# Attention phase schedule: new slots for the second feed-forward half and the first-half denominators, and a later first-half weighing on the Pool queue

A Trainium2 kernel in raw Bass, reviewed for correctness before it was run.

## The reference

~~~python
import numpy as np
import jax
import jax.numpy as jnp
def _softmax(x, axis=-1):
    return jax.nn.softmax(x, axis=axis)
def _gelu(x):
    return jax.nn.gelu(x, approximate=True)
def _silu(x):
    return jax.nn.silu(x)
def _sigmoid(x):
    return jax.nn.sigmoid(x)
def _layernorm(x, axis=-1, eps=1e-05):
    m = jnp.mean(x, axis=axis, keepdims=True)
    v = jnp.var(x, axis=axis, keepdims=True)
    return (x - m) / jnp.sqrt(v + eps)
def _scatter_add(tgt, idx, src, axis=0):
    return tgt.at[idx].add(src)
def _segment_sum(src, seg, n):
    return jax.ops.segment_sum(src, seg, n)
kernel_name = 'mk_flamingo_gated_d1_seqx_r2_7afba2'
def setup_inputs(seed: int=0):
    np.random.seed(seed)
    _w = jnp.asarray
    def _rec_inputs():
        import jax
        import jax.numpy as jnp
        _rk = jax.random.key(seed)
        x = -0.0002928 + 1 * jax.random.normal(jax.random.fold_in(_rk, 1), (8, 512, 1024), jnp.float32)
        _lenS = 512 - jax.random.randint(jax.random.fold_in(_rk, 7), (8,), 0, max(1, 512 // 4) + 1, jnp.int32)
        _lenS2 = 512 - jax.random.randint(jax.random.fold_in(_rk, 8), (8,), 0, max(1, 512 // 4) + 1, jnp.int32)
        _ctx_2048P = jax.random.normal(jax.random.fold_in(_rk, 11), (8, 16, 1024), jnp.float32)
        _ctx_2048c = jax.random.dirichlet(jax.random.fold_in(_rk, 511), 0.3 * jnp.ones((16,), jnp.float32), (8, 512))
        _ctx_2048t = jnp.einsum('bsk,bkd->bsd', _ctx_2048c, _ctx_2048P)
        _ctx_2048t = _ctx_2048t * jax.lax.rsqrt(jnp.mean(jnp.square(_ctx_2048t)) + 1e-12) * 0.953939
        ctx_2048 = -1.39393e-06 + 0.999914 * (_ctx_2048t + 0.3 * jax.random.normal(jax.random.fold_in(_rk, 611), (8, 512, 1024), jnp.float32))
        _validS = jnp.arange(512)[None, :] < _lenS[:, None]
        _validS2 = jnp.arange(512)[None, :] < _lenS2[:, None]
        _causal = jnp.tril(jnp.ones((512, 512), dtype=bool))
        mask_Bx1x2048_fk1 = jnp.where(jnp.ones((8, 1, 1024), dtype=bool), 1.0, 0.0).astype(jnp.float32)
        _g = jax.random.normal(jax.random.fold_in(_rk, 9001), (2, 1), jnp.float32)
        _g = jnp.sign(_g) * jnp.maximum(jnp.abs(_g), 1.0) + (_g == 0) * 1.0
        g_xattn = _g[0]
        g_ffn = _g[1]
        return (x, ctx_2048, mask_Bx1x2048_fk1, g_xattn, g_ffn)
    x, ctx_2048, mask_Bx1x2048_fk1, g_xattn, g_ffn = _rec_inputs()
    def _L0_xattn_setup():
        import math
        import jax, jax.numpy as jnp
        import numpy as np
        SIZE = 512
        HEADS = 16
        HEAD_DIM = SIZE // HEADS
        B, T, S = (2, 1024, 1024)
        NEG = 1000000.0
        key = jax.random.key(seed)
        ks = jax.random.split(key, 10)
        target = jax.random.normal(ks[0], (B, SIZE, T), dtype=jnp.float32)
        source = jax.random.normal(ks[1], (B, SIZE, S), dtype=jnp.float32)
        target_mask = (jax.random.uniform(ks[2], (B, 1, T)) > 0.1).astype(jnp.float32)
        source_mask = (jax.random.uniform(ks[3], (B, 1, S)) > 0.1).astype(jnp.float32)
        scale = 1.0 / math.sqrt(SIZE)
        Wq = jax.random.normal(ks[4], (SIZE, SIZE), dtype=jnp.float32) * scale
        Wk = jax.random.normal(ks[5], (SIZE, SIZE), dtype=jnp.float32) * scale
        Wv = jax.random.normal(ks[6], (SIZE, SIZE), dtype=jnp.float32) * scale
        bq = jax.random.normal(ks[7], (SIZE,), dtype=jnp.float32) * 0.01
        bk = jax.random.normal(ks[8], (SIZE,), dtype=jnp.float32) * 0.01
        bv = jax.random.normal(ks[9], (SIZE,), dtype=jnp.float32) * 0.01
        return {'target': target, 'source': source, 'target_mask': target_mask, 'source_mask': source_mask, 'Wq': Wq, 'bq': bq, 'Wk': Wk, 'bk': bk, 'Wv': Wv, 'bv': bv}
    _L0_xattn_all = _L0_xattn_setup()
    _L0_xattn_in = {k: v for k, v in _L0_xattn_all.items() if k in ('Wq', 'bq', 'Wk', 'bk', 'Wv', 'bv')}
    del _L0_xattn_all
    def _L0_ffn_setup():
        import jax, jax.numpy as jnp
        import numpy as np
        FP8 = jnp.float8_e4m3fn
        key = jax.random.key(seed)
        k1, k2 = jax.random.split(key)
        input1 = jax.random.normal(k1, (2, 2048, 1024), dtype=jnp.float32)
        input2 = jax.random.normal(k2, (1024, 1024), dtype=jnp.float32)
        scale = jnp.array(0.5, dtype=jnp.float32)
        scale1 = jnp.array(0.5, dtype=jnp.float32)
        return {'input1': input1, 'input2': input2, 'scale': scale, 'scale1': scale1}
    _L0_ffn_all = _L0_ffn_setup()
    _L0_ffn_in = {k: v for k, v in _L0_ffn_all.items() if k in ('input2', 'scale', 'scale1')}
    del _L0_ffn_all
    return {'x': x, 'ctx_2048': ctx_2048, 'mask_Bx1x2048_fk1': mask_Bx1x2048_fk1, 'g_xattn': g_xattn, 'g_ffn': g_ffn, 'L0_xattn_Wq': _L0_xattn_in['Wq'], 'L0_xattn_bq': _L0_xattn_in['bq'], 'L0_xattn_Wk': _L0_xattn_in['Wk'], 'L0_xattn_bk': _L0_xattn_in['bk'], 'L0_xattn_Wv': _L0_xattn_in['Wv'], 'L0_xattn_bv': _L0_xattn_in['bv'], 'L0_ffn_input2': _L0_ffn_in['input2'], 'L0_ffn_scale': _L0_ffn_in['scale'], 'L0_ffn_scale1': _L0_ffn_in['scale1']}
def reference(x, ctx_2048, mask_Bx1x2048_fk1, g_xattn, g_ffn, L0_xattn_Wq, L0_xattn_bq, L0_xattn_Wk, L0_xattn_bk, L0_xattn_Wv, L0_xattn_bv, L0_ffn_input2, L0_ffn_scale, L0_ffn_scale1):
    import jax
    import jax.numpy as jnp
    def _L0_xattn_ref(target, source, target_mask, source_mask, Wq, bq, Wk, bk, Wv, bv):
        import math
        import jax, jax.numpy as jnp
        import numpy as np
        SIZE = 512
        HEADS = 16
        HEAD_DIM = SIZE // HEADS
        B, T, S = (2, 1024, 1024)
        NEG = 1000000.0
        b, _, t = target.shape
        s = source.shape[-1]
        q = jnp.einsum('oc,bct->bot', Wq, target) + bq[None, :, None]
        k = jnp.einsum('oc,bcs->bos', Wk, source) + bk[None, :, None]
        v = jnp.einsum('oc,bcs->bos', Wv, source) + bv[None, :, None]
        q = q.reshape(b, HEADS, HEAD_DIM, t)
        k = k.reshape(b, HEADS, HEAD_DIM, s)
        v = v.reshape(b, HEADS, HEAD_DIM, s)
        dot = jnp.einsum('bhdt,bhds->bhts', q, k) / math.sqrt(HEAD_DIM)
        mask = target_mask[:, :, :, None] * source_mask[:, :, None, :]
        dot = mask * dot - (1.0 - mask) * NEG
        amap = jax.nn.softmax(dot, axis=-1) * mask
        out = jnp.einsum('bhts,bhds->bhdt', amap, v)
        return out.reshape(b, HEADS * HEAD_DIM, t)
    def _L0_ffn_ref(input1, input2, scale, scale1):
        import jax, jax.numpy as jnp
        import numpy as np
        FP8 = jnp.float8_e4m3fn
        q1 = (input1 * scale).astype(FP8)
        q2 = (input2 * scale1).astype(FP8)
        d1 = q1.astype(jnp.float32) * (1.0 / scale)
        d2 = q2.astype(jnp.float32) * (1.0 / scale1)
        return jnp.einsum('bmk,kn->bmn', d1, d2)
    x = x + jnp.tanh(g_xattn[0]) * _L0_xattn_ref(_layernorm(x, axis=-1), ctx_2048, mask_Bx1x2048_fk1, mask_Bx1x2048_fk1, L0_xattn_Wq, L0_xattn_bq, L0_xattn_Wk, L0_xattn_bk, L0_xattn_Wv, L0_xattn_bv)
    x = x + jnp.tanh(g_ffn[0]) * _L0_ffn_ref(_layernorm(x, axis=-1), L0_ffn_input2, L0_ffn_scale, L0_ffn_scale1)
    return x
_drawn_inputs = setup_inputs
def setup_inputs(seed=0):
    import zlib
    import numpy as np
    out = dict(_drawn_inputs(seed))
    spreads = {}
    factors = {'L0_xattn_bq': 42.156, 'L0_xattn_bk': 200.0, 'L0_xattn_bv': 200.0}
    for name, (base, spread) in spreads.items():
        noise = np.random.default_rng([zlib.crc32(name.encode()), seed]).standard_normal(out[name].shape)
        drawn = base * np.exp(spread * noise) if base else spread * noise
        out[name] = jnp.asarray(drawn.astype(out[name].dtype))
    for name, factor in factors.items():
        out[name] = (out[name] * factor).astype(out[name].dtype)
    return out
~~~

## The kernel before

This version passed the check below.

Parts that the change does not touch are left out, as marked.

~~~python
from contextlib import ExitStack
import concourse.bass as bass
from concourse import mybir
ALU = mybir.AluOpType
ACT = mybir.ActivationFunctionType
AX = mybir.AxisListType.X
F32 = mybir.dt.float32
F32R = mybir.dt.float32r
BF16 = mybir.dt.bfloat16
U32 = mybir.dt.uint32
P = 128
HALF = 512
EPS = 1e-5
NEG_Q, NEG_K = 8000.0, 125.0
EXPONENT_BITS = 0x7F800000
F8_MIN_NORMAL = 2.0 ** -6
ROUND_TO_4_BITS = 1.5 * 2.0 ** 20
F8_OVERFLOW = 2.0 ** 120 / 1.8
def counted(value):
    return not isinstance(value, int) or value > 0
def flamingo_gated_layer(nc, x, ctx, mask, g_xattn, g_ffn, Wq, bq, Wk, bk, Wv, bv, W2, scale, scale1, out):
    B, C, T = x.shape
    S = ctx.shape[2]
    HEADS, D = 16, C // 16
    CB = C // P
    QH = P // D
    QUADS = C // P
    NQ = B * QUADS
    SJ = S // P
    TH = T // HALF
    TC = HALF // P
    KC = T // P
    INV_SQRT_D = 1.0 / float(D) ** 0.5
# ... lines 34 to 36 left out
    q_scr = nc.dram_tensor("q_scr", [2, B * C, T], F32, kind="Internal").ap()
    k_scr = nc.dram_tensor("k_scr", [2, B * C, S], F32, kind="Internal").ap()
    v_scr = nc.dram_tensor("v_scr", [NQ, S, P], F32, kind="Internal").ap()
    inv_scr = nc.dram_tensor("inv_scr", [TH, QH, HALF], F32, kind="Internal").ap()
    qx_scr = nc.dram_tensor("qx_scr", [2, B, T], F32, kind="Internal").ap()
    kx_scr = nc.dram_tensor("kx_scr", [4, B, S], F32, kind="Internal").ap()
    ctxs = ExitStack()
    with ctxs:
        def sem(name, stack=ctxs):
            return stack.enter_context(nc.semaphore(name))
        def sb(name, shape, dt, stack=ctxs):
            return stack.enter_context(nc.sbuf_tensor(name, shape, dt))
        def pb(name, shape, dt, stack=ctxs):
            return stack.enter_context(nc.psum_tensor(name, shape, dt))
# ... lines 51 to 71 left out
        STG = 4
# ... lines 73 to 202 left out
        with ExitStack() as at:
            NSLOT = 2 * SJ * QH
            KX, KS = 98, 100
            PR = 4
            XLEAD = 19
            NB3 = 3
            k_st, q_st = [], []
            for i in range(2):
                k_st.append(sb(f"k_st{i}", [P, QH, S], F32R, at))
                q_st.append(sb(f"q_st{i}", [P, TH, QH, HALF], F32R, at))
            probs = sb("probs", [P, PR, QH, HALF], F32, at)
            pair_sum = sb("pair_sum", [P, 2, QH, HALF], F32, at)
            o_raw = sb("o_raw", [P, TH, HALF], F32, at)
            den = sb("den", [P, HALF], F32, at)
            inv_b = sb("inv_b", [P, TH, HALF], F32, at)
            res = [sb(f"res{i}", [P, T], F32, at) for i in range(2)]
            y = sb("y", [P, T], F32, at)
            big = sb("big", [P, T], F32, at)
            y8 = sb("y8", [P, T], BF16, at)
            isnan = sb("isnan", [P, T], BF16, at)
            y8_t = sb("y8_t", [P, KC, P], BF16, at)
            v_t = [sb(f"v_t{i}", [P, SJ, P], F32, at) for i in range(2)]
            sums = [pair_sum[:, 0], pair_sum[:, 1], stage[:, :, :], stage_hi[:, :, :].bitcast(F32)]
            s_bank, o_bank, d_bank, x_bank = bank[0:3], bank[3], bank[4], bank[5:8]
            NB, NB_LAST = len(bank), 5
            GK = CB * 2
            GV = SJ
            G = 2 * GK + GV
            G_MAX = 12
            def slots_of_group(g):
                first = XLEAD + 4 * (g - G_MAX)
                return range(first, min(first + 4, NSLOT)) if g >= G_MAX else range(0)
            def bank_of_group(g, more):
                return bank[g % NB] if more else bank[g % NB_LAST]
            def first(b):
                return isinstance(b, int) and b == 0
            def w_bank(n, cb):
                return bank[(4, 4, 0)[n] + cb]
            def run_batches(eng, batch):
                batch(0, True)
                if B > 2:
                    with eng.Fori(1, B - 1) as b:
                        batch(b, True)
                batch(B - 1, False)
            STACK_DMAS = 4
            NORM_STEPS = 15
            def real(n):
                return not isinstance(n, int) or 0 <= n < NQ
            def loads_of_parity(m, p):
                return 8 * (m - p) + 16
            def maxima_at(n, k):
                return (n + 1, 1, k - XLEAD) if k >= XLEAD else (n, 0, k + NSLOT - XLEAD)
            def s_bank_of(n, k):
                return s_bank[(NSLOT * n + k) % NB3]
            F_JOBS = {23: "max1", 39: "ffn0", 51: "ffn1", 55: "max0"}
            DEN_AT = {35: 0, 47: 1, 59: 2}
            DEN_AFTER = {3: 3, 11: 4}
            NG, GROUPS_0 = 5, 2
            SUM_OF_GROUP = (1, 3, 6, 5, 7)
            GROUP_OF_SUM = {1: 0, 3: 1, 6: 2, 5: 3, 7: 4}
            MERGED = (0, 2, 4)
            JOBS = []
            for k in range(NSLOT):
                JOBS.append(("tile", k))
                if k in F_JOBS:
                    JOBS.append((F_JOBS[k], k))
            JOB_AT = {job: at_ for at_, job in enumerate(JOBS)}
            def x_bank_of(n, kind, k):
                return x_bank[(len(JOBS) * n + JOB_AT[kind, k]) % NB3]
            def quad_of_job(n, kind, k):
                if kind == "tile":
                    return maxima_at(n, k)[0]
                return {"ffn0": n - 2, "ffn1": n - 2, "max1": n, "max0": n + 1}[kind]
            def freed(n, kind, k):
                place, back = JOB_AT[kind, k], 0
                while True:
                    place -= NB3
                    if place < 0:
                        place, back = place + len(JOBS), back + 1
                    if back > 3:
                        return None, 0
                    was, slot = JOBS[place]
                    m = quad_of_job(n - back, was, slot)
                    if not real(m):
                        continue
                    if was == "tile":
                        return max_done, 2 * NSLOT * m + 2 * (maxima_at(0, slot)[2] + 1)
                    if was in ("ffn0", "ffn1"):
                        return ffn_added, 2 * m + (was == "ffn1") + 1
                    return max_copied, 2 * m + (was == "max1") + 1
            def tile_of_max(i):
                return i // 32, i % 16 // 4, i % 4, i % 32 // 16
            LAST = NQ - 1
            FFN_AT = (39, 51)
            def ordinary(m):
                return real(m) and m != LAST
            def run_periods(period):
                for n in range(NQ + 2):
                    period(n, n % 2)
            with nc.Block() as block:
                @block.gpsimd
                def _(pool):
                    def invert_std(b):
                        pool.wait_ge(ve_done, b + 1)
                        nc.gpsimd.tensor_tensor(rstd[:, :], ve[:, :], neg_half[:, :], ALU.pow).then_inc(rstd_done, 1)
                    def batch(b, more):
                        for e in range(2 * GK):
                            if e == GK and more:
                                invert_std(b + 1)
                            pool.wait_ge(qk_hi, b * 2 * GK + e + 1)
                            if counted(32 * (b * (2 * GK // STG) + e // STG)):
                                pool.wait_ge(qk_stored[e % STG], 32 * (b * (2 * GK // STG) + e // STG))
                            g = e if e < GK else e + GV
                            nc.gpsimd.tensor_tensor(stage_lo[:, e % STG], stage[:, g % STG], stage_hi[:, e % STG].bitcast(F32),
                                                    ALU.subtract).then_inc(qk_lo, 1)
                    def wait_stage_free():
                        for i in range(STG):
                            pool.wait_ge(v_stored[i], 16 * B * (GV // STG))
                            pool.wait_ge(qk_stored[i], 32 * B * (2 * GK // STG))
                    def wait_sum_free(n, r):
                        m, was = (n, r - 4) if r >= 4 else (n - 1, r + 4)
                        if m < 0:
                            return
                        if was in MERGED:
                            pool.wait_ge(merged[was // 2], 16 * (m + 1))
                        else:
                            pool.wait_ge(den_done, NG * m + GROUP_OF_SUM[was] + 1)
                    def mask_inverse(m, th):
                        pool.wait_ge(inv_done, 2 * (2 * m + th) + 1)
                        pool.wait_ge(gates_masked, m + 1)
                        nc.gpsimd.tensor_tensor(inv_c[:, :], inv_c[:, :], gtm_c[:, th], ALU.mult).then_inc(inv_done, 1)
                    def invert_std_2(m):
                        if m == LAST:
                            pool.wait_ge(last_done, 10)
                        else:
                            pool.wait_ge(norm_done, NORM_STEPS * m + 6)
                        nc.gpsimd.tensor_tensor(rs2[:, :], ve2[:, :], neg_half[:, 0:1], ALU.pow).then_inc(rs2_done, 1)
                    def add_pair(n, r):
                        a = 2 * r % PR
                        wait_sum_free(n, r)
                        for h in range(QH):
                            if (r, h) == (5, 1) and n > 0:
                                invert_std_2(n - 1)
                            pool.wait_ge(exp_done, NSLOT * n + 2 * QH * r + QH + h + 1)
                            nc.gpsimd.tensor_tensor(sums[r % 4][:, h], probs[:, a, h], probs[:, a + 1, h],
                                                    ALU.add).then_inc(pair_done, 1)
                    def merge(n, r):
                        pool.wait_ge(pair_done, QH * (SJ * n + r + 1))
                        pool.dma_start(sums[r % 4], sums[r % 4 - 1], accum_op=ALU.add).then_inc(merged[r // 2], 16)
                    def weigh(m, th):
                        pool.wait_ge(o_copied, 2 * m + th + 1)
                        pool.wait_ge(inv_spread[th], 16 * (m + 1))
                        if th == 0:
                            if m > 0:
                                pool.wait_ge(norm_done, NORM_STEPS * m)
                            done = half_weighed
                        else:
                            if m > 0:
                                pool.wait_ge(norm_done, NORM_STEPS * m)
                            done = norm_done
                        nc.gpsimd.tensor_tensor(y[:, th * HALF:(th + 1) * HALF], o_raw[:, th], inv_b[:, th],
                                                ALU.mult).then_inc(done, 1)
                    def add_residual(m, p):
                        pool.wait_ge(half_weighed, m + 1)
                        pool.wait_ge(norm_done, NORM_STEPS * m + 1)
                        pool.wait_ge(res_loaded[p], loads_of_parity(m, p))
                        nc.gpsimd.tensor_tensor(res[p][:, :], res[p][:, :], y[:, :], ALU.add).then_inc(norm_done, 1)
                    def period(n, p):
                        for r in range(SJ):
                            if n == 0 and r == 2:
                                wait_stage_free()
                            if real(n) and (n < LAST or r < SJ - 2):
                                add_pair(n, r)
                            if real(n) and r - 1 in MERGED:
                                merge(n, r)
                            if r == 2 and ordinary(n - 1):
                                mask_inverse(n - 1, 1)
                                weigh(n - 1, 0)
                            if r == 6 and ordinary(n):
                                mask_inverse(n, 0)
                            if r == 3 and ordinary(n - 1):
                                weigh(n - 1, 1)
                                add_residual(n - 1, 1 - p)
                            if n - 1 == LAST and r == 4:
                                invert_std_2(LAST)
                    pool.memset(ident_f[:, :], 0.0).then_inc(ident_done, 1)
                    pool.wait_ge(ident_done, 1)
                    pool.affine_select(out=ident_f[:, :], in_=ident_f[:, :], compare_op=ALU.not_equal, fill=1.0,
                                       base=0, pattern=[[-1, P]], channel_multiplier=1).then_inc(ident_done, 1)
                    pool.memset(ones[:, :], 1.0).then_inc(ident_done, 1)
                    pool.memset(neg_half[:, :], -0.5).then_inc(ident_done, 1)
                    nc.gpsimd.memset(max_hl[:, :].bitcast(F32), 0.0).then_inc(init_done, 1)
                    pool.wait_ge(ident_done, 4)
                    invert_std(0)
                    run_batches(pool, batch)
                    run_periods(period)
                @block.sync
                def _(sp):
                    def load_mask(b):
                        sp.dma_start(m_b[:, :], mask[b, 0, :].partition_broadcast(P)).then_inc(m_loaded, 16)
                    def batch(b, more):
                        if not more:
                            sp.wait_ge(clo_done, B * CB)
                            stack_k(0, 0)
                        for g in range(G):
                            if not more and g == 4:
                                sp.wait_ge(xlo_done, B * CB)
                                stack_q(0, 0, 0)
                                stack_q(0, 1, 0)
                            if not more and g == GK + GV:
                                sp.wait_ge(w2_done, B)
                                load_v(0, 0)
                            if not more and g == G - 4:
                                set_max(0, 0, 0)
                            if not more and g == G - 2:
                                sp.wait_ge(group_done, B * G)
                                stack_k(1, 1)
                                stack_q(1, 0, 1)
                            if g == GK and more:
                                sp.wait_ge(evacuated, b * G + GK)
                                load_mask(b + 1)
                            if GK <= g < GK + GV:
                                j = g - GK
                                sp.wait_ge(v_masked, b * GV + j + 1)
                                dst = v_scr[bass.ds(b * QUADS, QUADS), j * P:(j + 1) * P, :].rearrange("q s d -> s q d")
                                src = stage[:, g % STG].rearrange("p (q d) -> p q d", q=QUADS)
                                sp.dma_start(dst, src).then_inc(v_stored[g % STG], 16)
                                continue
                            to, gg, e = (k_scr, g, g) if g < GK else (q_scr, g - GK - GV, g - GV)
# ... lines 432 to 498 left out
                    def turn_last():
                        for h in range(2):
                            sp.wait_ge(last_done, 10 + F8_STEPS * (h + 1))
                            if h == 0:
                                sp.wait_ge(ffn_done, 2 * LAST)
                            sp.dma_start_transpose(y8_t[:, 4 * h:4 * h + 4, :], y8[:, h * HALF:(h + 1) * HALF]).then_inc(last_turned[h], 16)
                    def store_last(p):
                        for h in range(2):
                            s = slice(h * HALF, (h + 1) * HALF)
                            sp.wait_ge(ffn_added, 2 * LAST + h + 1)
                            sp.dma_start(out_rows[bass.ds(LAST * P, P), s], res[p][:, s]).then_inc(half_stored[h], 16)
                    def load_res(m, p):
                        if counted(16 * (m - 1)):
# ... lines 512 to 516 left out
                    def period(n, p):
                        if n > 0 and real(n + 1):
                            stack_k(n + 1, 1 - p)
                        if ordinary(n - 1):
                            move_den(n - 1, 1)
                            load_res(n - 1, 1 - p)
                        if real(n + 1):
                            stack_q(n + 1, 1, 1 - p)
                        if real(n):
                            set_max(n, 1, p)
                        if ordinary(n - 1):
                            move_inv(n - 1, 1)
                            spread_inv(n - 1, 1)
                        if ordinary(n - 2):
                            turn_y8(n - 2)
                        if real(n):
# ... lines 533 to 535 left out
                        if real(n) and real(n + 2):
                            stack_q(n + 2, 0, p)
                        if ordinary(n):
                            move_den(n, 0)
                        if ordinary(n - 2):
                            store(n - 2, p)
                        if real(n + 1):
                            set_max(n + 1, 0, 1 - p)
                        if ordinary(n):
                            move_inv(n, 0)
                            spread_inv(n, 0)
                        if n == LAST:
                            load_res(n, p)
                        if n - 2 == LAST:
                            turn_last()
                            store_last(p)
# ... lines 552 to 569 left out
                    run_periods(period)
                    sp.wait_ge(out_stored, 16 * LAST)
                    for i in range(2):
                        sp.wait_ge(half_stored[i], 16)
                @block.scalar
                def _(act):
# ... lines 576 to 666 left out
                            act.wait_ge(max_set, 16 * (2 * m + th))
                        nc.scalar.activation(max_rows[:, :], x_bank_of(n, f"max{th}", k)[0:2 * QH * TC, 0:P],
                                             ACT.Copy).then_inc(max_copied, 1)
                    def scale_rstd(m):
                        act.wait_ge(rs2_done, m + 1)
                        nc.scalar.activation(rss[:, :], scl[:, :], ACT.Copy, scale=rs2[:, 0:1]).then_inc(norm_done, 1)
                        act.wait_ge(norm_done, NORM_STEPS * m + 7)
                        nc.scalar.activation(nb2[:, :], mv2[:, 0:1], ACT.Copy, scale=rss[:, 1:2]).then_inc(norm_done, 1)
                    def normalize_last(m, p):
                        act.wait_ge(rs2_done, m + 1)
                        nc.scalar.activation(rss[:, :], scl[:, :], ACT.Copy, scale=rs2[:, 0:1]).then_inc(last_normed, 1)
                        act.wait_ge(last_normed, 1)
                        nc.scalar.activation(nb2[:, :], mv2[:, 0:1], ACT.Copy, scale=rss[:, 1:2]).then_inc(last_normed, 1)
                        act.wait_ge(last_normed, 2)
                        for h in range(2):
                            s = slice(h * HALF, (h + 1) * HALF)
                            nc.scalar.activation(y[:, s], res[p][:, s], ACT.Identity, bias=nb2[:, 0:1],
                                                 scale=rss[:, 0:1]).then_inc(last_normed, 1)
                    def normalize(m, p):
                        act.wait_ge(norm_done, NORM_STEPS * m + 8)
                        nc.scalar.activation(y[:, :], res[p][:, :], ACT.Identity, bias=nb2[:, 0:1],
                                             scale=rss[:, 0:1]).then_inc(norm_done, 1)
                    def mask_gates(m):
                        act.wait_ge(tm_loaded, 16 * TH * (m + 1))
                        if m == 0:
                            act.wait_ge(chain_done, 1)
                        if counted(4 * m):
                            act.wait_ge(inv_done, 4 * m)
                        nc.scalar.activation(gtm_c[:, :, :], tm_c[:, :, :], ACT.Copy, scale=g1[:, 0:1]).then_inc(gates_masked, 1)
                    def period(n, p):
                        for k in range(NSLOT):
                            if real(n):
                                exp(n, k)
                            if k == 46 and real(n):
                                mask_gates(n)
                            if k == 3 and ordinary(n - 1):
                                copy_o(n - 1, 1)
                            if k == 12 and ordinary(n - 1):
                                copy_den(n - 1, 1)
                            if k == 20 and real(n):
                                minus_high(n, 1)
                            if k == 52 and real(n + 1):
                                minus_high(n + 1, 0)
                            if k == 23 and real(n):
                                copy_max(n, n, 1, 23)
                            if k == 35 and real(n):
                                copy_o(n, 0)
                            if k == 48 and ordinary(n):
                                copy_den(n, 0)
                            if k == 50 and ordinary(n - 1):
                                scale_rstd(n - 1)
                            if k == 51 and ordinary(n - 1):
                                normalize(n - 1, 1 - p)
                            if k == 55 and real(n + 1):
                                copy_max(n, n + 1, 0, 55)
                        if n - 1 == LAST:
                            normalize_last(LAST, 1 - p)
                    for cb in range(CB):
                        act.dma_start(c_raw[:, cb], ctx[0, cb * P:(cb + 1) * P, :]).then_inc(c_loaded[cb], 16)
                    act.dma_start(bias_k[:, :], bk.rearrange("(a p) -> p a", p=P), allow_slow_non_contiguous=True).then_inc(bias_loaded, 16)
                    act.dma_start(bias_q[:, :], bq.rearrange("(a p) -> p a", p=P), allow_slow_non_contiguous=True).then_inc(bias_loaded, 16)
                    act.wait_ge(ident_done, 2)
                    nc.scalar.activation(neg_ident[:, :], ident_f[:, :], ACT.Copy, scale=-1.0).then_inc(ident_copied, 1)
                    split_ctx(0)
                    high_w(0)
                    run_batches(act, batch)
                    run_periods(period)
                @block.tensor
                def _(pe):
                    def turn_w(n):
                        pe.wait_ge(w_loaded[n], 16)
                        for cb in range(CB):
                            if n == 1:
                                pe.wait_ge(lo_done, cb + 1)
                            if n == 2:
                                pe.wait_ge(evacuated, cb + 1)
                            for ob in range(CB):
                                last = nc.tensor.transpose(w_bank(n, cb)[:, ob * P:(ob + 1) * P],
                                                           w_nat[:, n, ob, cb * P:(cb + 1) * P], ident_f[:, :])
                            last.then_inc(w_turned, 1)
                    def before_group(g):
                        if g == 0:
                            pe.wait_ge(lo_done, CB)
                        if g == 2:
                            turn_w(1)
                        if g == 3:
                            pe.wait_ge(m_copied, 1)
                        if g == 4:
                            pe.wait_ge(lo_done, 2 * CB)
                        if g == 6:
                            turn_w(2)
                        if g == GK:
                            pe.wait_ge(lo_done, 3 * CB)
                    def batch(b, more):
                        for g in range(G):
# ... lines 762 to 842 left out
                    def denominators_last(r):
                        pe.wait_ge(exp_done, NSLOT * LAST + 2 * QH * (r + 1))
                        if r == SJ - 2:
                            pe.wait_ge(last_inverse, 1)
# ... lines 847 to 851 left out
                    def ffn_last(n):
                        for part in range(2):
                            pe.wait_ge(last_turned[part], 16)
                            for half, at_ in ((0, FFN_AT[0]), (1, FFN_AT[1])):
                                if part == 0:
                                    wait_bank(n, f"ffn{half}", at_)
# ... lines 858 to 876 left out
                    def slot(n, p, k):
# ... lines 878 to 882 left out
                        if k % 4 == 3:
                            if k >= 7 and real(n):
                                times_v(n, p, (k - 7) // 4)
                            if k < 7 and real(n - 1):
                                times_v(n - 1, 1 - p, 15)
                        if k in DEN_AT and real(n):
                            if (n, DEN_AT[k]) == (LAST, NG - 3):
                                denominators_last(SJ - 2)
                            else:
                                denominators(n, DEN_AT[k])
                        if k in DEN_AFTER and real(n - 1):
                            if (n - 1, DEN_AFTER[k]) == (LAST, NG - 1):
                                denominators_last(SJ - 1)
                            else:
# ... lines 897 to 899 left out
                        if k == 55 and real(n + 1):
                            turn_max(n, k, n + 1, 0)
                        if k in FFN_AT and ordinary(n - 2):
                            ffn(n, k, n - 2, FFN_AT.index(k))
                    def period(n, p):
                        for k in range(NSLOT):
                            slot(n, p, k)
                        if n - 2 == LAST:
                            ffn_last(n)
                    pe.wait_ge(ident_done, 4)
# ... lines 910 to 916 left out
                def _(dve):
# ... lines 918 to 1067 left out
                    def low_max(m, th):
                        R = QH * TC
# ... lines 1070 to 1098 left out
                    def invert_last():
                        dve.wait_ge(den_done, NG * LAST + GROUPS_0)
                        dve.wait_ge(half_weighed, LAST)
                        nc.vector.reciprocal(inv_b[:, 0], d_bank[:, :]).then_inc(last_inverse, 1)
                        dve.wait_ge(last_inverse, 1)
# ... lines 1104 to 1111 left out
                        nc.vector.tensor_tensor(y[:, a], o_raw[:, 0], inv_b[:, 0], ALU.mult).then_inc(last_done, 1)
                        dve.wait_ge(last_done, 1)
                        dve.wait_ge(res_loaded[p], loads_of_parity(m, p))
                        nc.vector.tensor_tensor(x1[:, a], x1[:, a], y[:, a], ALU.add).then_inc(last_done, 1)
                        dve.wait_ge(last_done, 2)
                        nc.vector.bn_stats(st2[:, 0], x1[:, a]).then_inc(last_done, 1)
                        dve.wait_ge(pv_done, 2 * SJ * (m + 1))
                        nc.vector.scalar_tensor_tensor(y[:, b], o_bank[:, :], g1[:, 0:1], m_b[:, b], ALU.mult,
                                                       ALU.mult).then_inc(last_done, 1)
                        dve.wait_ge(den_done, NG * (m + 1))
                        nc.vector.reciprocal(inv_b[:, 1], d_bank[:, :]).then_inc(last_done, 1)
                        dve.wait_ge(last_done, 5)
                        nc.vector.tensor_tensor(y[:, b], y[:, b], inv_b[:, 1], ALU.mult).then_inc(last_done, 1)
                        dve.wait_ge(last_done, 6)
                        nc.vector.tensor_tensor(x1[:, b], x1[:, b], y[:, b], ALU.add).then_inc(last_done, 1)
                        dve.wait_ge(last_done, 7)
                        nc.vector.bn_stats(st2[:, 1], x1[:, b]).then_inc(last_done, 1)
                        dve.wait_ge(last_done, 8)
                        nc.vector.bn_aggr(mv2[:, :], st2[:, :, :]).then_inc(last_done, 1)
                        dve.wait_ge(last_done, 9)
                        dve.wait_ge(rs2_done, m)
                        nc.vector.tensor_scalar(ve2[:, :], mv2[:, 1:2], EPS, None, ALU.add).then_inc(last_done, 1)
                    def round_last(m):
                        for h in range(2):
                            s = slice(h * HALF, (h + 1) * HALF)
                            dve.wait_ge(last_normed, 3 + h)
                            for step in range(F8_STEPS):
                                dve.wait_ge(last_done, 10 + F8_STEPS * h + step)
                                if step == 3:
                                    dve.wait_ge(y8_turned, 16 * m)
                                f8_step(step, y[:, s], big[:, s], y8[:, s], isnan[:, s]).then_inc(last_done, 1)
                    NORM_AT = {43: (2, 3), 44: (4,), 45: (5,), 59: (9, 10)}
                    NORM_AT_2 = {3: (11,), 11: (12,), 27: (13, 14)}
                    def slot(n, p, k):
                        m, odd, i = maxima_at(n, k)
                        if real(m):
                            maximum(n, m, i, k)
                        if k == 19 and real(n):
                            split_max(n, 1)
                        if k == 51 and real(n + 1):
                            split_max(n + 1, 0)
                        if k == 22 and real(n):
                            low_max(n, 1)
                        if k == 54 and real(n + 1):
                            low_max(n + 1, 0)
                        if k == 19 and ordinary(n - 1):
                            invert(n - 1, 1)
                        if k == 55 and ordinary(n):
                            invert(n, 0)
                        if k == 49 and n == LAST:
                            invert_last()
                        if k in FFN_AT and real(n - 2):
                            add_ffn(n, n - 2, p, FFN_AT.index(k), k)
                        if ordinary(n - 1):
                            for step in NORM_AT.get(k, ()):
                                norm(n - 1, 1 - p, step)
                        if ordinary(n - 2):
                            for step in NORM_AT_2.get(k, ()):
                                norm(n - 2, p, step)
                    def period(n, p):
                        for k in range(NSLOT):
                            if n - 1 == LAST and k == 28:
                                finish_last(LAST, 1 - p)
                            slot(n, p, k)
                        if n - 1 == LAST:
                            round_last(LAST)
                    setup()
                    low_ctx(0)
                    low_w(0)
                    run_batches(dve, batch)
                    run_periods(period)
_INS = ['x', 'ctx_2048', 'mask_Bx1x2048_fk1', 'g_xattn', 'g_ffn', 'L0_xattn_Wq', 'L0_xattn_bq', 'L0_xattn_Wk',
        'L0_xattn_bk', 'L0_xattn_Wv', 'L0_xattn_bv', 'L0_ffn_input2', 'L0_ffn_scale', 'L0_ffn_scale1']
def kernel(**inputs):
    import numpy as _np
    import concourse.bacc as _bacc
    from concourse import mybir as _mybir
    from concourse.bass_utils import run_bass_kernel_spmd as _run
    nc = _bacc.Bacc("TRN2", target_bir_lowering=False, num_devices=1)
    arrays, args = {}, []
    for name in _INS:
        a = _np.ascontiguousarray(inputs[name])
        arrays[f"in_{name}_dram"] = a
        args.append(nc.dram_tensor(f"in_{name}_dram", a.shape, _mybir.dt.from_np(a.dtype), kind="ExternalInput").ap())
    shape = arrays["in_x_dram"].shape
    args.append(nc.dram_tensor("out_0_dram", shape, _mybir.dt.float32, kind="ExternalOutput").ap())
    flamingo_gated_layer(nc, *args)
    r = _run(nc, [arrays], core_ids=[0])
    return r.results[0]["out_0_dram"]
~~~

## The change

The change rebalances the 64-slot software pipeline of the attention and feed-forward phase. The second feed-forward half moves from slot 51 to 47, and the second denominator group of the first half moves from 47 to 51. The denominator copy, its inversion and the last quad's inversion move later to match. On the Pool queue the first-half weighing moves from step 2 to step 3, so that the pair sums of step 3 are not held up behind the previous quad's rounding steps.

~~~diff
--- before.py
+++ after.py
@@ -253,10 +253,10 @@
             def maxima_at(n, k):
                 return (n + 1, 1, k - XLEAD) if k >= XLEAD else (n, 0, k + NSLOT - XLEAD)
             def s_bank_of(n, k):
                 return s_bank[(NSLOT * n + k) % NB3]
-            F_JOBS = {23: "max1", 39: "ffn0", 51: "ffn1", 55: "max0"}
-            DEN_AT = {35: 0, 47: 1, 59: 2}
+            F_JOBS = {23: "max1", 39: "ffn0", 47: "ffn1", 55: "max0"}
+            DEN_AT = {35: 0, 51: 1, 59: 2}
             DEN_AFTER = {3: 3, 11: 4}
             NG, GROUPS_0 = 5, 2
             SUM_OF_GROUP = (1, 3, 6, 5, 7)
             GROUP_OF_SUM = {1: 0, 3: 1, 6: 2, 5: 3, 7: 4}
@@ -292,9 +292,9 @@
                     return max_copied, 2 * m + (was == "max1") + 1
             def tile_of_max(i):
                 return i // 32, i % 16 // 4, i % 4, i % 32 // 16
             LAST = NQ - 1
-            FFN_AT = (39, 51)
+            FFN_AT = (39, 47)
             def ordinary(m):
                 return real(m) and m != LAST
             def run_periods(period):
                 for n in range(NQ + 2):
@@ -376,12 +376,12 @@
                             if real(n) and r - 1 in MERGED:
                                 merge(n, r)
                             if r == 2 and ordinary(n - 1):
                                 mask_inverse(n - 1, 1)
-                                weigh(n - 1, 0)
                             if r == 6 and ordinary(n):
                                 mask_inverse(n, 0)
                             if r == 3 and ordinary(n - 1):
+                                weigh(n - 1, 0)
                                 weigh(n - 1, 1)
                                 add_residual(n - 1, 1 - p)
                             if n - 1 == LAST and r == 4:
                                 invert_std_2(LAST)
@@ -710,9 +710,9 @@
                             if k == 23 and real(n):
                                 copy_max(n, n, 1, 23)
                             if k == 35 and real(n):
                                 copy_o(n, 0)
-                            if k == 48 and ordinary(n):
+                            if k == 52 and ordinary(n):
                                 copy_den(n, 0)
                             if k == 50 and ordinary(n - 1):
                                 scale_rstd(n - 1)
                             if k == 51 and ordinary(n - 1):
@@ -1155,11 +1155,11 @@
                         if k == 54 and real(n + 1):
                             low_max(n + 1, 0)
                         if k == 19 and ordinary(n - 1):
                             invert(n - 1, 1)
-                        if k == 55 and ordinary(n):
+                        if k == 57 and ordinary(n):
                             invert(n, 0)
-                        if k == 49 and n == LAST:
+                        if k == 53 and n == LAST:
                             invert_last()
                         if k in FFN_AT and real(n - 2):
                             add_ffn(n, n - 2, p, FFN_AT.index(k), k)
                         if ordinary(n - 1):
~~~

## The check

The check is the build for the chip, then a run in the instruction-level simulator with its race detector on. The run must end, and the outputs must be finite and agree with the reference within bounds. The ways it can end:

A. it passes
B. a data race: two accesses to the same memory (SBUF, PSUM or DRAM) that nothing orders, a PSUM bank conflict among them
C. a semaphore race: a wait that different increments can meet, or an increment or clear that is not ordered with a wait and can change what the wait sees
D. deadlock or hang: instructions wait on each other for ever, whether the build finds the cycle, the simulator stops, or the run times out
E. NaN or inf turns up in an output or on the way
F. wrong values: finite, but they differ from the reference by more than the check allows
G. a read of memory that was never written or still holds another tile's data, or an access out of bounds
H. the build refuses the kernel: no space, an operand or instruction that the hardware rules do not allow, or a check of the builder such as low-precision accumulation
I. the chip stops the program with an error

## The review, before the run

Numbers used: B = 8 and QUADS = 4, so NQ = 32, LAST = 31, and `run_periods` runs n = 0..33.

**Pool, `weigh(n-1, 0)` at r == 3.** It waits for `norm_done` 15·(n-1), which DVE reaches at slot 27 of period n. `add_pair(n, 3)` needs exp through slot 31. Program order still puts it before `weigh(n-1, 1)` and `add_residual`. `invert_last` waits `half_weighed >= LAST`, which is met at r = 3 of period 31, well before slot 53. Safe on the visible lines; the waits of `copy_o` and `spread_inv` are not shown.

**Denominators.** Group 1 (sum 3) is now issued at PE slot 51, copied at ACT 52 and inverted at DVE 57. Group 2 reuses `d_bank` at slot 59, still after the copy. `wait_sum_free(n, 7)` needs `den_done` 5n+2 from PE slot 51, and PE does not need Pool r = 7 to get there. `mask_inverse(n, 0)` at r = 6 waits for DVE 57. The probs that exp slots 56–63 reuse belong to r = 5, which is already added. No cycle.

**Last quad's inverse.** `denominators_last(6)` at PE 59 waits `last_inverse`, which comes from DVE 53. That needs `den_done` 5·31+2 from PE 51. Safe.

**SP order.** `move_den(n, 0)` waits for ACT 52, and `set_max(n+1, 0)` behind it needs ACT 55. The order still fits.

**Rotating PSUM banks, `x_bank_of`.** This is the place that deserves the least trust. A job's bank is its index in `JOBS` modulo `NB3 = 3`, so moving a job changes its bank.
- `ffn0` follows tile 39: index 41, and 41 % 3 = 2.
- Old `ffn1` followed tile 51: index 54, and 54 % 3 = 0.
- New `ffn1` follows tile 47: index 50, and 50 % 3 = 2.

There are 68 jobs per period in both versions, so the two feed-forward halves now share one bank in every period.

In ordinary periods this works. `ffn(n, k, ...)` handles one half per call, and DVE's `add_ffn` at slot 39 frees the bank before slot 47.

`ffn_last` is different. Its outer loop is `for part in range(2)`, gated by `last_turned[part]`. Each part is half of the contraction, since `turn_last` fills `y8_t[:, 4 * h:4 * h + 4, :]`. The inner loop visits both output halves, so both accumulations are open at once and need two banks.

At n = 33, part 0, half 1, it calls `wait_bank(n, "ffn1", 47)`, which takes its target from `freed`. From index 50, `freed` steps back to 47 (tile 45) and 44 (tile 42). Both belong to quad 34, which is not real, so it continues. Index 41 is `ffn0` of quad 31, which is real, and it returns `ffn_added, 2 * m + 0 + 1` = 63.

PE therefore waits for `ffn_added >= 63` before half 1 of part 0. That increment is DVE's `add_ffn` of half 0 in period 33, which must wait for half 0 to be finished. Half 0 is finished only in part 1, later in the same in-order PE program. PE waits for DVE, DVE waits for PE, and `store_last` on SP waits for 63 as well.

In the old version the walk from index 54 stays on indices divisible by 3 within the period and never meets `ffn0` of quad 31. It ends in an earlier period at a completed job.

The bodies of `wait_bank` and `add_ffn` are hidden, but their roles follow from `freed`. If the wait were absent, the second half's opening matmul would clear the first half's written bits in the shared bank, as the Trainium skill's PSUM page describes, and the sums would be wrong.

**Shapes, dtypes, numerics, space.** No operand's shape or dtype and no allocation changes. The order of the den groups and of the ffn halves is the same.

Chances: A 5%, B 3%, C 1%, D 87%, E 0.5%, F 2%, G 0.5%, H 0.5%, I 0.5%.
Forecast: D.

## The result

The version deadlocked.

~~~text
DeadlockException: Deadlock detected!
simulate(): machine quiescent with 31 timeline(s) still parked — deadlock:
  core 0 I-25876: parked on DeviceAcquire { device: Engine { engine: PE, component: WAIT_STAGE }, role: OTHER, parts: DeviceParts { mask: 65535, mode: 0 } }
  core 0 I-25876: parked on SemWait { wait: SyncWait { sync_type: semaphore, id: 190, ant_name: Some("ffn_added"), wait_mode: sem_ge_imm, wait_value: Some(63), wait_reg: None }, receive_overhead_ns: 29 }
  core 0 I-25877: parked on DeviceAcquire { device: Engine { engine: PE, component: WAIT_STAGE }, role: OTHER, parts: DeviceParts { mask: 65535, mode: 0 } }
  core 0 I-25878: parked on DeviceAcquire { device: Engine { engine: PE, component: WAIT_STAGE }, role: OTHER, parts: DeviceParts { mask: 65535, mode: 0 } }
  core 0 I-25879: parked on DeviceAcquire { device: Engine { engine: PE, component: WAIT_STAGE }, role: OTHER, parts: DeviceParts { mask: 65535, mode: 0 } }
  core 0 I-25881: parked on DeviceAcquire { device: Engine { engine: PE, component: WAIT_STAGE }, role: OTHER, parts: DeviceParts { mask: 65535, mode: 0 } }
  core 0 I-25882: parked on DeviceAcquire { device: Engine { engine: PE, component: WAIT_STAGE }, role: OTHER, parts: DeviceParts { mask: 65535, mode: 0 } }
  core 0 I-25883: parked on DeviceAcquire { device: Engine { engine: PE, component: WAIT_STAGE }, role: OTHER, parts: DeviceParts { mask: 65535, mode: 0 } }
  core 0 I-25884: parked on DeviceAcquire { device: Engine { engine: PE, component: WAIT_STAGE }, role: OTHER, parts: DeviceParts { mask: 65535, mode: 0 } }
  core 0 I-32277: parked on SemWait { wait: SyncWait { sync_type: semaphore, id: 189, ant_name: Some("ffn_done"), wait_mode: sem_ge_imm, wait_value: Some(63), wait_reg: None }, receive_overhead_ns: 7 }
  core 0 I-32279: parked on DeviceAcquire { device: Engine { engine: DVE, component: WAIT_STAGE }, role: OTHER, parts: DeviceParts { mask: 65535, mode: 0 } }
  core 0 I-32284: parked on DeviceAcquire { device: Engine { engine: DVE, component: WAIT_STAGE }, role: OTHER, parts: DeviceParts { mask: 65535, mode: 0 } }
  core 0 I-32286: parked on SemWait { wait: SyncWait { sync_type: semaphore, id: 97, ant_name: Some("barrier_Pool_Activation
~~~

## The repair

A later version passed the same check. Against the failing version:

~~~diff
--- before.py
+++ after.py
@@ -248,19 +248,19 @@
             NORM_STEPS = 15
             def real(n):
                 return not isinstance(n, int) or 0 <= n < NQ
             def loads_of_parity(m, p):
                 return 8 * (m - p) + 16
             def maxima_at(n, k):
                 return (n + 1, 1, k - XLEAD) if k >= XLEAD else (n, 0, k + NSLOT - XLEAD)
             def s_bank_of(n, k):
                 return s_bank[(NSLOT * n + k) % NB3]
-            F_JOBS = {23: "max1", 39: "ffn0", 47: "ffn1", 55: "max0"}
+            F_JOBS = {23: "max1", 43: "ffn0", 47: "ffn1", 55: "max0"}
             DEN_AT = {35: 0, 51: 1, 59: 2}
             DEN_AFTER = {3: 3, 11: 4}
             NG, GROUPS_0 = 5, 2
             SUM_OF_GROUP = (1, 3, 6, 5, 7)
             GROUP_OF_SUM = {1: 0, 3: 1, 6: 2, 5: 3, 7: 4}
             MERGED = (0, 2, 4)
             JOBS = []
             for k in range(NSLOT):
                 JOBS.append(("tile", k))
@@ -287,19 +287,19 @@
                         continue
                     if was == "tile":
                         return max_done, 2 * NSLOT * m + 2 * (maxima_at(0, slot)[2] + 1)
                     if was in ("ffn0", "ffn1"):
                         return ffn_added, 2 * m + (was == "ffn1") + 1
                     return max_copied, 2 * m + (was == "max1") + 1
             def tile_of_max(i):
                 return i // 32, i % 16 // 4, i % 4, i % 32 // 16
             LAST = NQ - 1
-            FFN_AT = (39, 47)
+            FFN_AT = (43, 47)
             def ordinary(m):
                 return real(m) and m != LAST
             def run_periods(period):
                 for n in range(NQ + 2):
                     period(n, n % 2)
             with nc.Block() as block:
                 @block.gpsimd
                 def _(pool):
                     def invert_std(b):
~~~

## Why

**The lines.** The change moves `ffn1` from slot 51 to slot 47 in both `F_JOBS` and `FFN_AT`. A job's PSUM bank is its place in `JOBS`: `x_bank[(len(JOBS) * n + JOB_AT[kind, k]) % NB3]`, with `NB3 = 3`. The slot number therefore also picks the bank.

- `ffn0` after tile 39 has index 41, and 41 % 3 = 2.
- `ffn1` after tile 51 had index 54, and 54 % 3 = 0.
- `ffn1` after tile 47 has index 50, and 50 % 3 = 2.

`JOBS` has 68 entries per period in every version, and both halves add the same 68·n. The two halves now share a bank in every period.

**Why only the last quad hangs.** Ordinary quads run one half per call, so DVE can add half 0 before PE starts half 1. For quad 31, `ffn_last` loops `part` outside and `half` inside, with `if part == 0:` before `wait_bank`. Both output halves are open at once.

**The target.** With n = 33, `freed` walks back from index 50. Index 47 is tile 45 and index 44 is tile 42, both of quad 34, which is not real. Index 41 is `ffn0` of quad 31. The result is `ffn_added, 2 * m + (was == "ffn1") + 1` = 63.

**Code order.** On PE: part 0 half 0, then the bank wait of part 0 half 1, then part 1 of both halves, where half 0 gets its remaining contraction. On DVE, in period 33: `add_ffn` for half 0, which waits for half 0 to be finished, then raises `ffn_added` to 63.

PE stands at the second item and waits for DVE. DVE stands at `add_ffn` and waits for what PE issues later in its own stream. The tool shows both ends: a PE instruction on `ffn_added` with `wait_value: Some(63)`, and I-32277 on `ffn_done` with `wait_value: Some(63)`. The lines with `WAIT_STAGE` are instructions stalled at those engines' wait stages.

The number 63 = 2·31 + 1 names half 0 of quad 31. In periods 31 and 32 the same walk gives 59 and 61. PE got past those, since its halves were then run one at a time.

**The repair.** It moves `ffn0` to slot 43 in `F_JOBS` and in `FFN_AT`. The two must agree, because `JOB_AT` is looked up by kind and slot. `ffn0` now has index 45, and 45 % 3 = 0; `ffn1` stays at 50, residue 2. At n = 33 the walk from 50 passes nothing real in periods 33 and 32. In period 31 it reaches index 45, `ffn0` of quad 29, with target 59. The walk from 45 reaches `ffn1` of quad 30, with target 62. Both are raised in earlier periods.

This is a cure. The two open sums have separate banks, and the wait still guards real reuse.

**Unrelated lines.** The moves of `DEN_AT`, `copy_den`, `invert`, `invert_last` and `weigh(n - 1, 0)` are untouched by the repair, and the repaired version passed.

**Not settled.** The tool text is cut off, so the other parked engines are not all named. The bodies of `wait_bank`, `ffn` and `add_ffn`, and the lines that raise `ffn_done`, are left out. The tool does not name the engine of I-32277; that it is DVE's `add_ffn` is inferred from the neighbouring I-32279 on DVE and from the value 63. That `ffn_done` reaches 63 only in part 1 is inferred from the loop and from that instruction being parked on it.

## On a chip

It would hang on a chip too: the cycle lies in semaphore waits and in the order of the engines' own programs, not in a rule of the checker. This rests on the code and on the Trainium skill's page "Debugging Trainium Hangs", which lists an unsatisfiable set of semaphore waits as a cause of kernel hangs.

## The review in hindsight

The forecast was right and named the cycle with the exact value. The deciding step was to compute job indices instead of reading the slot numbers as times only: 41 and 50 leave the same remainder by 3. The review then ran `freed` by hand at n = 33, where the tiles that normally stand between the two jobs are no longer real.

It also separated ordinary periods, where sharing a bank works, from `ffn_last`, where the part loop keeps both sums open. The run bears this out, since PE passed the waits for 59 and 61.

One sentence is right but leaves something out. It says that without the wait the second half's opening matmul "would clear the first half's written bits". Each half is `HALF = 512` fp32 columns, which fills a 2 KiB bank, so it would overwrite the first half's data as well. The forecast does not depend on this.

## What to carry to other kernels

Where a buffer or bank is chosen by a job's position in a rotation, moving the job in the schedule can also move its bank, and those of the jobs it passes. After such a move, recompute the index modulo the number of banks for every pair of jobs that can be open together. Work through the drain periods separately: jobs that usually lie between two users drop out there, and a loop order used only at the end may hold several accumulations open. A wait for a bank must never have as its target a result that needs later instructions of the waiting engine.
